# A change to a kernel

A Trainium2 kernel in raw Bass. Each change is traced through the code before it is run; then its result is given, and at the end why.

## The inputs

From the reference program:

~~~python
kernel_name = 'mk_gnn_ffn_d1_gnn_r8_0b0455'
~~~

The reference program's inputs, by name, type and shape:

~~~text
x: float32 [1250, 768]
src: int32 [20000]
dst: int32 [20000]
L0_gnn_W_fc: float32 [64, 64]
L0_gnn_attn_l: float32 [12, 64]
L0_gnn_attn_r: float32 [12, 64]
L0_gnn_W_res: float32 [64, 64]
L0_ffn_gate_w: float32 [32, 768]
L0_ffn_W1: float32 [32, 768, 256]
L0_ffn_b1: float32 [32, 256]
L0_ffn_W2: float32 [32, 256, 256]
L0_ffn_b2: float32 [32, 256]
L0_ffn_W3: float32 [32, 256, 256]
L0_ffn_b3: float32 [32, 256]
L0_ffn_Wl: float32 [32, 256, 768]
L0_ffn_bl: float32 [32, 768]
~~~

## The kernel

This version passes the check below. Parts that the changes do not touch are left out, as marked.

~~~python
from contextlib import ExitStack
import concourse.bass as bass
from concourse import mybir
ALU = mybir.AluOpType
ACT = mybir.ActivationFunctionType
AX = mybir.AxisListType
F32 = mybir.dt.float32
BF16 = mybir.dt.bfloat16
F16 = mybir.dt.float16
I32 = mybir.dt.int32
U32 = mybir.dt.uint32
RMAX = bass.bass_isa.ReduceOp.max
P = 128
SLOPE = 0.2
LN_EPS = 1e-5
WSLOTS = 4
BIAS1 = 0
BLEAD = 4
TRIOS = ((0, 3), (3, 6), (6, 9), (9, 10))
BT = 4
SLOTS = 16
APB = 10
MAX_RANGE = 60.0
FAR = 8192.0
GROUPS = (0, 43, 60, 74, 86, 96, 105, 113, 121, 129, 136, 142, 149, 155, 157)
class Chain:
    def __init__(self, eng, sem):
        self.eng, self.sem, self.n = eng, sem, 0
    def link(self, ins):
        ins.then_inc(self.sem, 1)
        self.n = self.n + 1
        self.eng.wait_ge(self.sem, self.n)
def at_col(a, i):
    return a[:, i:i + 1] if isinstance(i, int) else a[:, bass.ds(i, 1)]
def at_mid(a, i):
    return a[:, i] if isinstance(i, int) else a[:, bass.ds(i, 1)].squeeze(1)
def run(eng, n, body, chain=None, links=0, first=False):
    n0 = chain.n if chain else 0
    if first:
        body(0, False)
    with eng.Fori(int(first), n - 1) as q:
        if chain:
            chain.n = n0 + q * links
        body(q, False)
    if chain:
        chain.n = n0 + (n - 1) * links
    body(n - 1, True)
def gnn_moe_kernel(nc, x, src, dst, W_fc, attn_l, attn_r, W_res, gate_w,
                   W1, b1, W2, b2, W3, b3, Wl, bl, out, h2_dram, y_dram, res_dram):
    N, F = x.shape
    H, D = attn_l.shape
    E = src.shape[0]
    NX, _, HID = W1.shape
    NT = -(-N // P)
    NP = NT * P
    LAST = N - (NT - 1) * P
    C6 = F // P
    HC = HID // P
    ET = E // P
    EREM = E - ET * P
    NE = ET + 1
    ETP = 160
    ET1 = ETP - P
    D1 = D + 1
    DX = D + 2
    FX = H * DX
    HH = H // 2
    OT = 2 * N // P
    NG = len(GROUPS) - 1
    NB = -(-NE // BT)
    RB = SLOTS // BT
    assert NT == 10 and F == 768 and H == 12 and D == 64 and NX == 32 and HID == 256
    assert GROUPS[-1] == NE and EREM == 32 and NP - N <= P
    h_dram = nc.dram_tensor("edge_rows", (NP, FX), F32, kind="Internal").ap()
    dm_dram = nc.dram_tensor("dst_cols", (NE * P,), BF16, kind="Internal").ap()
    with ExitStack() as ctx:
        def sb(name, shape, dt=F32):
            return ctx.enter_context(nc.sbuf_tensor(name, shape, dt))
        def sem(name):
            return ctx.enter_context(nc.semaphore(name))
        banks = [ctx.enter_context(nc.psum_tensor(f"bank{i}", [P, 512], F32)) for i in range(6)]
        duo = ctx.enter_context(nc.psum_tensor("duo", [P, 2, 512], F32))
        def carve(mem, at_float, shape, dt=F32, parts=P):
            n = 1
# ... lines 85 to 89 left out
            if dt != F32:
                a = a.bitcast(dt)
            if len(shape) > 1:
                names = "abcd"[:len(shape)]
                a = a.rearrange(f"p ({' '.join(names)}) -> p {' '.join(names)}",
                                **{c: d for c, d in zip(names[:-1], shape)})
            return a
        xs = sb("xs", [P, NT * F])
        hres = sb("hres", [P, NT * F])
        ring = sb("ring", [P, SLOTS * FX])
        aggw = sb("aggw", [P, NT * H * D1 + 16 * HID])
        sm = sb("sm", [P, NE * H + NE * H // 2])
        ohr = sb("ohr", [P, SLOTS, P])
        base = xs[:, :].rearrange("p (t f) -> p t f", t=NT)
        hT = hres[:, :].rearrange("p (t c n) -> p t c n", t=NT, c=C6)
        G = ring[:, :].rearrange("p (s h e) -> p s h e", s=SLOTS, h=H)
# ... lines 106 to 109 left out
        wt = [duo[:, i, 0:BT * H].rearrange("p (s h) -> p s h", h=H) for i in range(2)]
# ... lines 111 to 134 left out
        def bias_bank(t, i):
            return banks[(4 + 2 * (t % 3) + i) % 6][:, 0:F // 2]
# ... lines 137 to 147 left out
        YR = 8
# ... lines 149 to 179 left out
        before = sb("before", [P, P], BF16)
        zeros = sb("zeros", [P, 1])
# ... lines 182 to 186 left out
        iota_p = sb("iota_p", [P, P], F16)
# ... lines 188 to 201 left out
        ndm = sb("ndm", [P, ETP])
# ... lines 203 to 228 left out
        sd = sb("sd", [P, 1])
# ... lines 230 to 282 left out
        oht_in = [sem(f"oht_in{i}") for i in range(4)]
        g_in = [sem(f"g_in{i}") for i in range(RB)]
        h2_out = [sem(f"h2_out{i}") for i in range(2)]
        w_in = [sem(f"w_in{i}") for i in range(WSLOTS)]
# ... lines 287 to 290 left out
        WE = 3 * NE
        WT = WE + 5 + WH * H
        WEND = W0 + NT * WT
        XS = 58
        X0, XK = XS + 4 * 2 * NT + 5, 20
        OC = [(0, 40), (40, 80), (80, 120), (120, NE)]
        AB = [(a, min(NE, a + APB)) for a in range(0, NE, APB)]
        SPRE = 8
        SBATCH = len(AB) - SPRE
        ZB = SBATCH + 2
        def sums_with(b):
            return range(SPRE + b, SPRE + b + 1) if b < SBATCH else ()
        def groups_by(b):
            return group_of(AB[sums_with(b)[-1]][1] - 1) + 1 if b < SBATCH else NG
        def group_of(j):
            return [g for g in range(NG) if GROUPS[g] <= j < GROUPS[g + 1]][0]
        def batch(b):
            return range(BT * b, min(NE, BT * b + BT))
        def batch_slots(b):
            k = BT * b % SLOTS
            return slice(k, k + len(batch(b)))
        def gathered(b):
            return sum(16 * len(batch(i)) for i in range(b % RB, b + 1, RB))
        def pair(g, i):
            return banks[2 + 2 * (g % 2) + i][:, 0:HH * D1].rearrange("p (h e) -> p h e", e=D1)
        block = ctx.enter_context(nc.Block())
        def rows(t):
            return LAST if t == NT - 1 else P
        def chunks(a, c):
            n = a.shape[-1] // P
            return a.rearrange("p (q c) -> p c q", c=n)[:, c, :]
        def part(a, c):
            return a[:, c * P:(c + 1) * P]
        def load_weight(tile, w_e, in_, c):
            if c == C6:
                return nc.sync.dma_start(tile.rearrange("p c m -> p (c m)"), w_e.rearrange("(p c) m -> p (c m)", p=P))                    .then_inc(in_, 16)
            return nc.sync.dma_start(tile, w_e.rearrange("(c p) m -> p c m", p=P)).then_inc(in_, 16)
        @block.sync
        def _(sp):
            def load_x(t):
                sp.dma_start(base[0:rows(t), t, :], x[t * P:t * P + rows(t), :]).then_inc(x_in[t], 16)
# ... lines 332 to 350 left out
            for t in range(NT):
# ... lines 352 to 354 left out
                sp.dma_start(h_dram[t * P:(t + 1) * P, :],
                             ring[:, t * FX:(t + 1) * FX]).then_inc(h_out, 16)
            def load_expert(e, s):
                for tile, w in ((w1s, W1), (w2s, W2), (w3s, W3), (wls, Wl)):
                    w_e = w[e] if isinstance(e, int) else w[bass.ds(e, 1), :, :].squeeze(0)
                    load_weight(tile[s], w_e, w_in[s], tile[s].shape[1])
# ... lines 361 to 398 left out
        def _(pool):
# ... lines 400 to 437 left out
            for k in range(NG):
                g.tensor_copy(first[:, k:k + 1], fd[:, GROUPS[k]:GROUPS[k] + 1]).then_inc(firsts_copied, 1)
            g.memset(dd[:, NE:ETP], 0.0).then_inc(firsts_copied, 1)
            pool.wait_ge(firsts_copied, NG + 1)
            for k in range(NG):
                g.tensor_scalar(dd[:, GROUPS[k]:GROUPS[k + 1]], sd_t[:, 1, GROUPS[k]:GROUPS[k + 1]],
                                first[:, k:k + 1], None, ALU.subtract).then_inc(dd_ready, 1)
            token_bound = pool.to_reg(NP - 1)
            row_bound = pool.to_reg(2 * NP - 1)
            pool.wait_ge(flag2_ready, 1)
            with pool.If(pool.value_load(flags[0:1, 1:2]) < 1):
                pool.wait_ge(si_ready, 1)
                pool.wait_ge(a2s_ready, 1)
                pool.wait_ge(h_out, 16 * NT)
                for j in range(NE):
                    if j >= SLOTS:
                        pool.wait_ge(edge_done, j - SLOTS + 1)
                    g.indirect_dma_start(ring[:, j % SLOTS * FX:(j % SLOTS + 1) * FX], None, h_dram,
                                         bass.IndirectOffsetOnAxis(si[:, j:j + 1], 0),
                                         bounds_check=token_bound, oob_is_err=False)\
                        .then_inc(g_in[j // BT % RB], 16)
            with pool.Else():
                g.iota(iota_n, pattern=[[1, NP]], base=0, channel_multiplier=0,
                       allow_small_or_imprecise_dtypes=True).then_inc(wide_iota, 1)
                pool.wait_ge(wide_step, WEND)
            def scale(t):
                g.tensor_tensor(agg4[:, t, :, 0:D], agg4[:, t, :, 0:D],
                                rden[:, t].unsqueeze(2).broadcast_to([P, H, D]), ALU.mult).then_inc(scaled, 1)
            def numbers(n):
                lo, hi = TRIOS[n]
                pool.wait_ge(m_ready, n + 1)
                pairs = [P, 2 * (hi - lo), 2, NX]
                g.tensor_tensor(slb[:, lo:hi].rearrange("p t k i n -> p (t k) i n"),
                                mk[:, lo:hi].rearrange("p t k n -> p (t k) n").unsqueeze(2).broadcast_to(pairs),
                                pid[:, lo:hi].rearrange("p t k i -> p (t k) i").unsqueeze(3).broadcast_to(pairs),
                                ALU.mult).then_inc(slb_ready, 1)
                g.tensor_tensor(ex[:, lo:hi, :], lg[:, lo:hi, :], mx8[:, lo:hi, 0:1].broadcast_to([P, hi - lo, NX]),
                                ALU.subtract).then_inc(ex_lg, 1)
            def one_hots(n):
                pool.wait_ge(rank_summed, n + 1)
                for t in range(*TRIOS[n]):
                    for k in range(2):
                        g.tensor_scalar(sla[:, t, k, :], iota_p[:, :], rank[:, t, k:k + 1], None, ALU.is_equal)\
                            .then_inc(sl_ready, 1)
            pool.wait_ge(rden_ready, 1)
# ... lines 483 to 495 left out
            def gather(e, b):
                ch.link(g.tensor_copy(gi[b][:, :], at_col(slot_g, e)))
                pool.sem_inc(gathers_begun, 1)
                g.indirect_dma_start(xg[b], None, h2_dram, bass.IndirectOffsetOnAxis(gi[b][:, 0:1], 0),
                                     bounds_check=token_bound, oob_is_err=False).then_inc(xg_in[b], 16)
            def scatter(e, b):
                ch.link(g.tensor_copy(so[b][:, :], at_col(slot_s, e)))
                pool.wait_ge(ya_ready, e + 1)
                pool.wait_ge(yd_ready, e + 1)
                pool.sem_inc(scatters_begun, 1)
                g.indirect_dma_start(y_dram, bass.IndirectOffsetOnAxis(so[b][:, 0:1], 0), ys[b], None,
                                     bounds_check=row_bound, oob_is_err=False).then_inc(y_out[b], 16)
# ... lines 508 to 517 left out
            def group(q, last):
                for s in range(WSLOTS):
                    e = q * WSLOTS + s
                    if not last:
                        pool.wait_ge(xg_turned, e + 1)
                        gather(e + WSLOTS, s)
                    pool.wait_ge(y_out[s % 2], q * 32 + 16 * (s // 2))
                    scatter(e, s % 2)
# ... lines 526 to 547 left out
        def _(dve):
# ... lines 549 to 551 left out
            def norm(t, xin, hout, var_ready, sd_ready, done):
                for i in range(2):
                    link(v.bn_stats(bns[:, i, :], xin[:, i * F // 2:(i + 1) * F // 2]))
                dve.wait_ge(done, t)
                link(v.bn_aggr(mv[:, :], bns[:, :, :]))
                v.tensor_scalar(ve[:, :], mv[:, 1:2], LN_EPS, None, ALU.add).then_inc(var_ready, 1)
                dve.wait_ge(sd_ready, t + 1)
                link(v.reciprocal(rstd[:, :], sd[:, :]))
                v.tensor_scalar(hout, xin if len(hout.shape) == 2 else xin.rearrange("p (q c) -> p q c", c=C6),
                                mv[:, 0:1], rstd[:, 0:1], ALU.subtract, ALU.mult).then_inc(done, 1)
            def norm1(t):
                dve.wait_ge(x_in[t], 16 if t < NT - 1 else 32)
                if t >= 2:
                    dve.wait_ge(h_turned, t - 1)
                norm(t, base[:, t], ht[t % 2], var1_ready, sd1_ready, h_ready)
            def compare(k):
                lo, hi = OC[k]
                dve.wait_ge(oht_in[k], 16)
                v.tensor_scalar(ohT[:, lo:hi, :], ohT[:, lo:hi, :], iota_c[:, 0:1], None, ALU.is_equal)\
                    .then_inc(oht_ready, 1)
            norm1(0)
            dve.wait_ge(edges_in, 16 * 6)
# ... lines 574 to 591 left out
            v.tensor_copy(bdx[:, :, 0:2 * D1:D1], bda[:, :, 0, :]).then_inc(bda_ready, 1)
            v.tensor_copy(bdx[:, :, 2 * D1:2 * DX], bda[:, :, 1, :]).then_inc(bda_ready, 1)
            dve.wait_ge(first_spread, 1)
            link(v.tensor_copy(fd[:, :], banks[1][:, 0:ETP]))
# ... lines 596 to 600 left out
            link(v.tensor_copy(dst_x[:, :], sd_t[:, 1, :]))
            for a in (ndm, dst_x):
                far = 1.0 if a is ndm else -1.0
                for lo, hi in ((EREM, 2 * EREM), (2 * EREM, P)):
                    v.memset(a[lo:hi, NE - 1:NE], far).then_inc(ndm_ready, 1)
            for t in range(3, NT):
                norm1(t)
                if t == NT - 2:
                    dve.wait_ge(const_ready, 1)
                    compare(0)
            compare(1)
            dve.wait_ge(dd_ready, NG)
            v.tensor_reduce(red[:, 2:3], dd[:, :], AX.X, ALU.max).then_inc(red_ready, 1)
            v.tensor_reduce(red[:, 3:4], dd[:, :], AX.X, ALU.min).then_inc(red_ready, 1)
            link(v.tensor_copy(first_i[:, :], first[:, :]))
            link(v.tensor_single_scalar(first_t[:, :], first_i[:, :], 7, ALU.logical_shift_right))
            link(v.tensor_copy(first_tf[:, :], first_t[:, :]))
            link(v.tensor_scalar(first_tf[:, :], first_tf[:, :], float(NT - 2), None, ALU.min))
            link(v.tensor_copy(first_t[:, :], first_tf[:, :]))
            link(v.scalar_tensor_tensor(first_r[:, :], first_tf[:, :], -float(P), first[:, :], ALU.mult, ALU.add))
            link(v.tensor_scalar(m0[:, :], first_r[:, :], iota_c[:, 0:1], None, ALU.is_le))
            link(v.tensor_scalar(m1[:, :], first_r[:, :], iota_c[:, 0:1], None, ALU.is_gt))
            compare(2)
            dve.wait_ge(small_turned, 1)
            v.tensor_copy(gateT[:, :, :], banks[1][:, 0:C6 * NX].rearrange("p (c n) -> p c n", c=C6))\
                .then_inc(smallT_ready, 1)
            v.tensor_copy(bT[:, :, :, :].rearrange("p k c n -> p (k c n)"),
                          banks[1][:, C6 * NX:C6 * NX + 3 * HC * NX]).then_inc(smallT_ready, 1)
            compare(3)
            dve.wait_ge(ft_ready, 4 * NT)
            v.tensor_reduce(red[:, 0:1], ftx[:, :, :, 0], AX.XY, ALU.max).then_inc(red_ready, 1)
            v.tensor_reduce(red[:, 1:2], ftx[:, :, :, 0], AX.XY, ALU.min).then_inc(red_ready, 1)
            a2 = a2x[:, :, :]
            link(v.tensor_copy(a2s[:, :, 0:H], a2))
            link(v.tensor_tensor(rest[:, :, :], a2, a2s[:, :, 0:H], ALU.subtract))
            link(v.tensor_copy(a2s[:, :, H:2 * H], rest[:, :, :]))
            link(v.tensor_tensor(a2s[:, :, 2 * H:3 * H], rest[:, :, :], a2s[:, :, H:2 * H], ALU.subtract))
            dve.wait_ge(red_turned, 1)
            for i, op in enumerate((ALU.max, ALU.min, ALU.max, ALU.min)):
                ins = v.tensor_reduce(r4[0:1, i:i + 1], banks[0][0:1, i * P:(i + 1) * P], AX.X, op)
            link(ins)
# ... lines 642 to 645 left out
            link(v.tensor_tensor(over[0:1, :], over[0:1, :], limit[0:1, :], ALU.is_gt))
            link(v.tensor_reduce(over1[0:1, :], over[0:1, :], AX.X, ALU.max))
            v.tensor_copy(flags[0:1, 1:2], over1[0:1, :]).then_inc(flag2_ready, 1)
            dve.wait_ge(top_spread, 1)
            link(v.tensor_copy(a_top[:, :], banks[1][:, 0:1]))
            link(v.tensor_scalar(m_all[:, :, :], a2, a_top[:, 0:1], None, ALU.add))
            v.scalar_tensor_tensor(a2s[:, :, 3 * H:4 * H], m_all[:, :, :], SLOPE, m_all[:, :, :], ALU.mult, ALU.max)\
                .then_inc(a2s_ready, 1)
            dve.wait_ge(a2s_ready, 1)
            dve.wait_ge(flag2_ready, 1)
            dve.wait_ge(ndm_ready, 4)
            def first_tile(g):
                return dve.value_load(first_t[0:1, g:g + 1], min_val=0, max_val=NT - 2)
            def prep(b, k):
                js = batch(b)
                zb = z[:, b % 2, 0:len(js), :]
                if k == 0:
                    dve.wait_ge(s_read, js[-1] // APB + 1)
                    dve.wait_ge(m_read, js[-1] // APB + 1)
                    dve.wait_ge(g_in[b % RB], gathered(b))
                    if b >= 2:
                        dve.wait_ge(w_ready, b - 1)
                    v.tensor_tensor(zb, s_dst[:, js[0]:js[-1] + 1, :], G[:, batch_slots(b), :, 0], ALU.add)\
                        .then_inc(z_ready2, 1)
                elif k == 1:
                    dve.wait_ge(z_ready2, 3 * b + 1)
                    v.scalar_tensor_tensor(zb, zb, SLOPE, zb, ALU.mult, ALU.max).then_inc(z_ready2, 1)
                elif k == 2:
                    dve.wait_ge(z_ready2, 3 * b + 2)
                    v.tensor_tensor(zb, zb, m_dst[:, js[0]:js[-1] + 1, :], ALU.subtract).then_inc(z_ready2, 1)
            def weigh(j):
                k = j % SLOTS
                w = wt[j // BT % 2][:, j % BT, :]
                v.tensor_tensor(G[:, k, :, 1:DX], G[:, k, :, 1:DX],
                                w.unsqueeze(2).broadcast_to([P, H, D1]), ALU.mult).then_inc(mult_done, 1)
            def add_group(g):
                t0 = first_tile(g)
                dve.wait_ge(edge_done, GROUPS[g + 1])
                if g:
                    dve.wait_ge(agg_added, 4 * g)
                for k, m in ((0, m0), (1, m1)):
                    for i in range(2):
                        a = agg4[:, bass.ds(t0 + k, 1), i * HH:(i + 1) * HH, :].squeeze(1)
                        v.scalar_tensor_tensor(a, pair(g, i), m[:, g:g + 1], a, ALU.mult, ALU.add)\
                            .then_inc(agg_added, 1)
            with dve.If(dve.value_load(flags[0:1, 1:2]) < 1):
                def select(g):
                    t0 = first_tile(g)
                    if g >= 2:
                        dve.wait_ge(sel_ready, 2 * g - 2)
                    v.tensor_scalar(half_sel[:, g % 2, :], at_mid(a2s, t0), m0[:, g:g + 1], None, ALU.mult)\
                        .then_inc(sel_ready, 1)
                    dve.wait_ge(sel_ready, 2 * g + 1)
                    v.scalar_tensor_tensor(sel[:, g, :], at_mid(a2s, t0 + 1), m1[:, g:g + 1], half_sel[:, g % 2, :],
                                           ALU.mult, ALU.add).then_inc(sel_ready, 1)
                def sums(k):
                    lo, hi = AB[k]
                    dve.wait_ge(s_done, k + 1)
                    v.tensor_reduce(s_dst[:, lo:hi, :],
                                    banks[k % 2][:, 0:4 * H * (hi - lo)]
                                    .rearrange("p (t k h) -> p t h k", k=4, h=H)[:, :, :, 0:3], AX.X, ALU.add)\
                        .then_inc(s_read, 1)
                select(0)
                for k in range(SPRE):
                    if k + 1 < groups_by(0):
                        select(k + 1)
                    sums(k)
                for k in range(3):
                    prep(0, k)
                done = 0
                for b in range(NB):
                    js = batch(b)
                    dve.wait_ge(w_ready, b + 1)
                    if b == 0:
                        for i in range(BT):
                            weigh(js[i])
                        for i in range(3):
                            prep(1, i)
                    else:
                        for i in range(BT):
                            if i < 3 and b + 1 < NB:
                                prep(b + 1, i)
                            if i < len(js):
                                weigh(js[i])
                    if b + 1 < SBATCH:
                        for g in range(groups_by(b), groups_by(b + 1)):
                            select(g)
                    for k in sums_with(b):
                        sums(k)
                    if b == ZB:
                        dve.wait_ge(agg_zeroed, 3)
                    while done < NG and GROUPS[done + 1] <= js[0] - 1:
                        assert b > ZB
                        add_group(done)
                        done += 1
# ... lines 741 to 744 left out
            with dve.Else():
                dve.wait_ge(h_out, 16 * NT)
                with dve.Fori(0, NT) as t:
                    n = t * WT + W0
                    dve.wait_ge(wide_iota, 1)
                    with dve.Fori(0, NE) as i:
                        dve.wait_ge(wide_step, n + i * 3)
                        v.tensor_scalar(ohs, iota_n, at_col(sd_t[:, 0, :], i), None, ALU.is_equal)\
# ... lines 753 to 764 left out
                    with dve.Fori(0, H) as h:
# ... lines 766 to 777 left out
                        dve.wait_ge(wide_step, c + 7)
                        v.tensor_reduce(m_row[:, :], p_row, AX.X, ALU.max).then_inc(wide_step, 1)
                        dve.wait_ge(wide_step, c + 8)
                        v.tensor_scalar(e_row, e_row, m_row[:, 0:1], 0.0, ALU.subtract, ALU.min)\
# ... lines 782 to 813 left out
            def norm2(t):
                dve.wait_ge(h2_ready, t)
                dve.wait_ge(sd2_ready, t + 1)
                link(v.reciprocal(rstd[:, :], sd2[:, t % 2:t % 2 + 1]))
                if t >= 2:
                    dve.wait_ge(h2_turned, t - 1)
                    dve.wait_ge(h2_out[t % 2], t // 2 * 16)
                v.tensor_scalar(xg[t % 2].rearrange("p (c q) -> p q c", c=C6),
                                base[:, t].rearrange("p (q c) -> p q c", c=C6),
                                nmean[:, t % 2:t % 2 + 1], rstd[:, 0:1], ALU.add, ALU.mult).then_inc(h2_ready, 1)
            def largest(t):
                dve.wait_ge(logits_read, t + 1)
                v.max(mx8[:, t, :], lg[:, t, :]).then_inc(maxed, 1)
                dve.wait_ge(maxed, t + 1)
                v.max_index(ix8[:, t, :], mx8[:, t, :], lg[:, t, :]).then_inc(maxed_index, 1)
            def choices(n):
                lo, hi = TRIOS[n]
                both = [P, 2 * (hi - lo), NX]
                dve.wait_ge(maxed_index, hi)
                link(v.tensor_copy(ixf[:, lo:hi, :], ix8[:, lo:hi, 0:2]))
                link(v.tensor_tensor(mk[:, lo:hi].rearrange("p t k n -> p (t k) n"),
                                     iota_x[:, :].unsqueeze(1).broadcast_to(both),
                                     ixf[:, lo:hi, :].rearrange("p t k -> p (t k)").unsqueeze(2).broadcast_to(both),
                                     ALU.is_equal))
                if hi == NT:
                    link(v.tensor_scalar(mk[:, NT - 1], mk[:, NT - 1], valid[:, 0:1], None, ALU.mult))
                v.tensor_tensor(msum[:, lo:hi, :], mk[:, lo:hi, 0, :], mk[:, lo:hi, 1, :], ALU.add).then_inc(m_ready, 1)
            def positions(n):
                lo, hi = TRIOS[n]
                m = hi - lo
                dve.wait_ge(rank_done, n + 1)
                link(v.tensor_tensor(rkm[:, 0:m], mk[:, lo:hi],
                                     banks[5][:, lo * NX:hi * NX].rearrange("p (t n) -> p t n", n=NX).unsqueeze(2)
                                     .broadcast_to([P, m, 2, NX]), ALU.mult))
                ins = v.tensor_reduce(rank[:, lo:hi, :].rearrange("p t k -> p (t k)"),
                                      rkm[:, 0:m].rearrange("p t k n -> p (t k) n"), AX.X, ALU.add)
                ins.then_inc(rank_summed, 1)
            def one_hots(n):
                dve.wait_ge(rank_summed, n + 1)
                for t in range(*TRIOS[n]):
                    for k in range(2):
                        v.tensor_scalar(sla[:, t, k, :], iota_p[:, :], rank[:, t, k:k + 1], None, ALU.is_equal)\
                            .then_inc(sl_last, 1)
# ... lines 857 to 916 left out
            def slot_weights():
                dve.wait_ge(slw_done, 1)
                link(v.tensor_copy(slot_v[:, 1, :], banks[4][:, 0:NX]))
                for i in range(1, 3):
                    link(v.tensor_tensor(slot_v[:, 1, :], slot_v[:, 1, :], banks[4][:, i * NX:(i + 1) * NX], ALU.add))
                dve.sem_inc(slots_ready, 1)
            def add_biases(ts):
                for t in ts:
                    dve.wait_ge(bias_done, t + 1)
                    for i in range(2):
                        v.tensor_tensor(base[:, t, i * F // 2:(i + 1) * F // 2],
                                        base[:, t, i * F // 2:(i + 1) * F // 2], bias_bank(t, i), ALU.add)\
                            .then_inc(base_ready, 1)
            def turn(e, b):
                dve.wait_ge(xg_turned, e + 1)
                v.tensor_copy(xgT[b][:, 3:6, :], duo[:, 1, 0:3 * P].rearrange("p (c n) -> p c n", c=3))\
                    .then_inc(xgT_d, 1)
# ... lines 934 to 951 left out
                def then(ins):
                    ins.then_inc(extra_step, 1)
                    step[0] += 1
                    dve.wait_ge(extra_step, step[0])
# ... lines 956 to 1034 left out
        def _(act):
# ... lines 1036 to 1049 left out
            def deviation(t, var_ready, sd_ready):
                act.wait_ge(var_ready, t + 1)
                a.activation(sd[:, :], ve[:, :], ACT.Sqrt).then_inc(sd_ready, 1)
            def turned(t):
                act.wait_ge(h_turned, t + 1)
                for i in range(2):
                    a.activation(hT[:, t, 3 * i:3 * i + 3, :],
                                 duo[:, i, 0:3 * P].rearrange("p (c n) -> p c n", c=3), ACT.Copy)\
                        .then_inc(hT_ready, 1)
            def rows_out(t):
                act.wait_ge(ft_done, t + 1)
                for i in range(2):
                    cols = banks[2 + 2 * (t % 2) + i][:, 0:FX // 2].rearrange("p (c n) -> p c n", c=C6 // 2)
                    a.activation(ftx[:, t, HH * i:HH * (i + 1), 0:D1].rearrange("p (c b) e -> p c b e", b=2),
                                 cols[:, :, 0:2 * D1].rearrange("p c (b e) -> p c b e", b=2), ACT.Copy)\
                        .then_inc(ft_ready, 1)
                    a.activation(a2x[:, t, HH * i:HH * (i + 1)].rearrange("p (c b) -> p c b", b=2),
                                 cols[:, :, 2 * D1:2 * DX], ACT.Copy).then_inc(ft_ready, 1)
            deviation(0, var1_ready, sd1_ready)
            for t in range(NT):
                if t + 1 < NT:
                    deviation(t + 1, var1_ready, sd1_ready)
                turned(t)
                if t >= 1:
                    rows_out(t - 1)
            rows_out(NT - 1)
            def one_hot(b):
                if b >= RB:
                    act.wait_ge(edge_done, BT * (b - RB + 1))
                js = batch(b)
                for j in js:
                    a.activation(ohr[:, j % SLOTS, :], iota_p[:, :], ACT.Abs, bias=ndm[:, j:j + 1])\
                        .then_inc(oh_made, 1)
                act.wait_ge(oh_made, js[-1] + 1)
                a.activation(ohr[:, batch_slots(b), :], ohr[:, batch_slots(b), :], ACT.Relu, scale=-1.0,
                             bias=ones_f[:, 0:1]).then_inc(oh_ready, 1)
            def weights(b):
                js = batch(b)
                act.wait_ge(z_ready2, 3 * b + 3)
                if b >= 2:
                    act.wait_ge(mult_done, BT * (b - 1))
                a.activation(wt[b % 2][:, 0:len(js), :], z[:, b % 2, 0:len(js), :], ACT.Exp).then_inc(w_ready, 1)
            act.wait_ge(const_ready, 1)
            act.wait_ge(flag2_ready, 1)
            with act.If(act.value_load(flags[0:1, 1:2]) < 1):
                act.wait_ge(ndm_ready, 4)
                def bound(k):
                    lo, hi = AB[k]
                    act.wait_ge(s_read, k + 1)
                    a.activation(m_dst[:, lo:hi, :],
                                 banks[k % 2][:, 0:4 * H * (hi - lo)]
                                 .rearrange("p (t k h) -> p t k h", k=4, h=H)[:, :, 3, :], ACT.Copy)\
                        .then_inc(m_read, 1)
                for b in range(2):
                    one_hot(b)
                for k in range(SPRE):
                    bound(k)
                weights(0)
                for b in range(NB):
                    if b + 1 < NB:
                        weights(b + 1)
                    for k in sums_with(b):
                        bound(k)
                    if b + 2 < NB:
# ... lines 1114 to 1116 left out
                    if SBATCH - 1 <= b < SBATCH + 2:
                        n = NT * H * D1 // 3
                        z0 = n * (b - SBATCH + 1)
                        a.activation(aggw[:, z0:z0 + n], zeros[:, :].broadcast_to([P, n]), ACT.Copy)\
                            .then_inc(agg_zeroed, 1)
            with act.Else():
# ... lines 1123 to 1126 left out
                with act.Fori(0, NT) as t:
                    with act.Fori(0, H) as h:
# ... lines 1129 to 1132 left out
                        act.wait_ge(wide_step, c + 9)
                        a.activation(e_row, e_row, ACT.Exp).then_inc(wide_step, 1)
            def deviation2(t):
                act.wait_ge(mean2_ready, t + 1)
                a.activation(agg4[:, t, :, 0:D], base[:, t].rearrange("p (h e) -> p h e", e=D), ACT.Square,
                             bias=nmean[:, t % 2:t % 2 + 1], accum_out=sq[:, t % 2:t % 2 + 1]).then_inc(sq_ready, 1)
                act.wait_ge(sq_ready, t + 1)
                a.activation(sd2[:, t % 2:t % 2 + 1], sq[:, t % 2:t % 2 + 1], ACT.Sqrt, bias=eps[:, 0:1],
                             scale=1.0 / F).then_inc(sd2_ready, 1)
            deviation2(0)
            def logits(t):
                act.wait_ge(logits_done, t + 1)
                a.activation(lg[:, t, :], banks[4][:, NX * (t % 2):NX * (t % 2 + 1)], ACT.Copy).then_inc(logits_read, 1)
# ... lines 1146 to 1159 left out
            act.wait_ge(ex_in, 2)
            a.activation(ex[:, :, :], ex[:, :, :], ACT.Exp).then_inc(ex_made, 1)
            a.activation(ex1[:, :], ex1[:, :], ACT.Exp).then_inc(ex_made, 1)
            act.wait_ge(ex_made, 2)
            act.sem_inc(ex_ready, 1)
            def turn(e, b):
                act.wait_ge(xg_turned, e + 1)
                a.activation(xgT[b][:, 0:3, :], duo[:, 0, 0:3 * P].rearrange("p (c n) -> p c n", c=3), ACT.Copy)\
                    .then_inc(xgT_a, 1)
            def gelu1(e, b):
                for m in range(HC):
                    act.wait_ge(l1_done, e * 2 + (m + 1))
                    a.activation(hid[0][b][:, m, :], banks[m][:, 0:P], ACT.Gelu,
                                 bias=at_col(bT[:, 0, m, :], e)).then_inc(g1_ready, 1)
            def group(q, last):
                for s in range(WSLOTS):
                    e, b = q * WSLOTS + s, s % 2
                    more = not (last and s == WSLOTS - 1)
                    for m in range(HC):
                        act.wait_ge(l2_done, e * 2 + (m + 1))
                        a.activation(hid[1][b][:, m, :], banks[2 + m][:, 0:P], ACT.Gelu,
                                     bias=at_col(bT[:, 1, m, :], e)).then_inc(g2_ready, 1)
                    if more:
                        gelu1(e + 1, 1 - b)
# ... lines 1184 to 1196 left out
            with act.If(act.value_load(flags[0:1, 2:3]) > 0):
                with act.Fori(0, OT) as j:
# ... lines 1199 to 1201 left out
                    for k in range(2):
                        act.wait_ge(extra_step, n + (6 if k == 0 else 9))
                        for m in range(HC):
                            a.activation(hid[k][0][:, m, :], banks[2 * k + m][:, 0:P], ACT.Gelu,
                                         bias=at_col(bT[:, k, m, :], e)).then_inc(extra_step, 1)
            act.wait_ge(gm_turned, 1)
            for i in range(3):
# ... lines 1209 to 1211 left out
        def _(pe):
            T = nc.tensor
# ... lines 1214 to 1228 left out
            def transposes(tile, done):
                for c in range(C6):
                    ins = T.transpose(duo[:, c // 3, P * (c % 3):P * (c % 3) + P],
                                      tile(c), ident[:, :])
                ins.then_inc(done, 1)
            def turn1(t):
                pe.wait_ge(h_ready, t + 1)
                if t:
                    pe.wait_ge(hT_ready, 2 * t)
                transposes(lambda c: ht[t % 2][:, c * P:(c + 1) * P], h_turned)
            turn1(0)
            pe.wait_ge(bda_ready, 3)
            for t in range(NT):
# ... lines 1242 to 1256 left out
                for c in range(C6):
                    n = 2 * DX * (c % 3)
                    ins = T.matmul(banks[2 + 2 * (t % 2) + c // 3][:, n:n + 2 * DX], hT[:, t, c, :], bdx[:, c, :],
                                   start=True, stop=True)
                ins.then_inc(ft_done, 1)
            pe.wait_ge(red_ready, 4)
            for i in range(4):
                ins = T.transpose(banks[0][0:1, i * P:(i + 1) * P], red[:, i:i + 1], ident[:, :])
            ins.then_inc(red_turned, 1)
            pe.wait_ge(smallT_ready, 2)
            pe.wait_ge(top_ready, 1)
            T.matmul(banks[1][:, 0:1], ones_f[0:1, :], r4[0:1, 0:1], start=True, stop=True).then_inc(top_spread, 1)
            pe.wait_ge(flag2_ready, 1)
            pe.wait_ge(a2s_ready, 1)
            with pe.If(pe.value_load(flags[0:1, 1:2]) < 1):
                pe.wait_ge(oht_ready, len(OC))
                def spread(k):
                    lo, hi = AB[k]
                    if k >= 2:
                        pe.wait_ge(m_read, k - 1)
                    for j in range(lo, hi):
                        g = group_of(j)
                        if j == lo or j == GROUPS[g]:
                            pe.wait_ge(sel_ready, 2 * g + 2)
                        n = 4 * H * (j - lo)
                        ins = T.matmul(banks[k % 2][:, n:n + 4 * H], ohT[:, j, :], sel[:, g, :],
                                       start=True, stop=True)
                    ins.then_inc(s_done, 1)
                for k in range(SPRE):
                    spread(k)
                for j in range(NE):
                    g = group_of(j)
                    if j % BT == 0:
                        for k in sums_with(j // BT):
                            spread(k)
                        pe.wait_ge(oh_ready, j // BT + 1)
                    if j == GROUPS[g] and g >= 2:
                        pe.wait_ge(agg_added, 4 * (g - 1))
                    pe.wait_ge(mult_done, j + 1)
                    for i in range(2):
                        ins = T.matmul(pair(g, i), ohr[:, j % SLOTS, :], G[:, j % SLOTS, i * HH:(i + 1) * HH, 1:DX],
                                       start=(j == GROUPS[g]), stop=(j == GROUPS[g + 1] - 1))
                    ins.then_inc(edge_done, 1)
            with pe.Else():
                for t in range(NT):
                    ins = T.transpose(banks[t // 4][0:H, P * (t % 4):P * (t % 4) + P], ftx[:, t, :, 0], ident[:, :])
                ins.then_inc(wide_step, 1)
                def count(i, n, at_start, at_stop):
                    pe.wait_ge(wide_step, n + i * 3 + 2)
                    for k in range(3):
                        m = min(512, NP - 512 * k)
                        ins = T.matmul(banks[k][:, 0:m], ohd, ohs[:, 512 * k:512 * k + m],
                                       start=at_start, stop=at_stop)
                    ins.then_inc(wide_step, 1)
                with pe.Fori(0, NT) as t:
                    n = t * WT + W0
                    count(0, n, True, False)
                    with pe.Fori(1, NE - 1) as i:
                        count(i, n, False, False)
                    count(NE - 1, n, False, True)
                    n = n + WE
                    with pe.Fori(0, H) as h:
                        c = n + h * WH + 5
                        pe.wait_ge(wide_step, c + 1)
                        for i in range(3):
                            m = min(512, NP - 512 * i)
                            ins = T.matmul(banks[3 + i][:, 0:m], ones_f[0:H, :], a1m[:, 512 * i:512 * i + m],
                                           start=True, stop=True)
# ... lines 1325 to 1338 left out
            def residual(t):
                if t >= 2:
                    pe.wait_ge(summed, 2 * t - 2)
                for c in range(C6):
                    n = P * (c % 3)
                    ins = T.matmul(banks[2 * (t % 2) + c // 3][:, n:n + P], hT[:, t, c, :], bd1[:, :],
                                   start=True, stop=True)
                ins.then_inc(res_done, 1)
            def turn2(t):
                pe.wait_ge(h2_ready, t + 1)
                if t:
                    pe.wait_ge(h2T_ready, 2 * t)
                transposes(lambda c: part(xg[t % 2], c), h2_turned)
            def ranks(n):
                pe.wait_ge(m_ready, n + 1)
                if n:
                    pe.wait_ge(rank_summed, n)
                for t in range(*TRIOS[n]):
                    T.matmul(banks[5][:, t * NX:(t + 1) * NX], before[:, :], msum[:, t, :], start=(t == 0), stop=True,
                             skip_group_check=True)
                    ins = T.matmul(banks[5][:, (t + 1) * NX:(NT + 1) * NX], ones_b[:, :],
                                   msum[:, t, :].unsqueeze(1).broadcast_to([P, NT - t, NX]), start=(t == 0), stop=True,
                                   skip_group_check=True)
                ins.then_inc(rank_done, 1)
# ... lines 1363 to 1378 left out
            def gates(t):
                pe.wait_ge(h2T_ready, t * 2 + 2)
                if t:
                    pe.wait_ge(logits_read, t)
                for c in range(C6):
                    ins = T.matmul(banks[4][:, NX * (t % 2):NX * (t % 2 + 1)], xgT[t % 2][:, c, :], gateT[:, c, :],
                                   start=(c == 0), stop=(c == C6 - 1))
                ins.then_inc(logits_done, 1)
# ... lines 1387 to 1406 left out
            def biases(ts):
                for t in ts:
                    if t >= 3:
                        pe.wait_ge(base_ready, 2 * (t - 2))
                    for i in range(2):
                        ins = T.matmul(bias_bank(t, i), gmT[:, t * P:(t + 1) * P],
                                       bln[:, i * F // 2:(i + 1) * F // 2], start=True, stop=True)
                    ins.then_inc(bias_done, 1)
            def turn(e, q, s):
                pe.wait_ge(xg_in[s], q * 16 + 16)
                pe.wait_ge(xgT_a, e)
                pe.wait_ge(xgT_d, e)
                transposes(lambda c: part(xg[s], c), xg_turned)
            def layer1(e, s, b, m, q):
                if m == 0:
                    pe.wait_ge(w_in[s], q * 64 + 64)
                    pe.wait_ge(xgT_a, e + 1)
                    pe.wait_ge(xgT_d, e + 1)
                pe.wait_ge(g1_ready, e * 2 + (m - 1) if not isinstance(e, int) or e > 0 else 0)
                for c in range(C6):
                    ins = T.matmul(banks[m][:, 0:P], part(w1s[s][:, c, :], m), xgT[b][:, c, :],
                                   start=(c == 0), stop=(c == C6 - 1))
                ins.then_inc(l1_done, 1)
            def layer(w, xin, done):
                for m in range(HC):
                    for c in range(HC):
                        ins = T.matmul(banks[2 + m][:, 0:P], part(w[:, c, :], m), xin[:, c, :],
                                       start=(c == 0), stop=(c == HC - 1))
                    ins.then_inc(done, 1)
# ... lines 1436 to 1514 left out
_INS = ['x', 'src', 'dst', 'L0_gnn_W_fc', 'L0_gnn_attn_l', 'L0_gnn_attn_r', 'L0_gnn_W_res', 'L0_ffn_gate_w',
        'L0_ffn_W1', 'L0_ffn_b1', 'L0_ffn_W2', 'L0_ffn_b2', 'L0_ffn_W3', 'L0_ffn_b3', 'L0_ffn_Wl', 'L0_ffn_bl']
def kernel(**inputs):
# ... lines 1518 to 1523 left out
    for name in _INS:
        a = _np.ascontiguousarray(inputs[name])
        arrays[f"in_{name}"] = a
        args.append(nc.dram_tensor(f"in_{name}", a.shape, _mybir.dt.from_np(a.dtype), kind="ExternalInput").ap())
    n, f = inputs['x'].shape
    padded = -(-n // 128) * 128
    out = nc.dram_tensor("out", (n, f), _mybir.dt.float32, kind="ExternalOutput").ap()
    h2 = nc.dram_tensor("h2", (padded, f), _mybir.dt.float32, kind="Internal").ap()
    y = nc.dram_tensor("y", (2 * padded, f), _mybir.dt.float32, kind="Internal").ap()
    res = nc.dram_tensor("res", (padded, f), _mybir.dt.float32, kind="Internal").ap()
# ... lines 1534 to 1537 left out
~~~

## The check

Each version is built for the chip and then run in the instruction-level simulator with its race detector on. The run must end, and the outputs must be finite and agree with the reference within bounds. A version can fail by a data race, a semaphore race, a deadlock, NaN or inf, wrong values, a read of memory that it has not written, or a refusal by the build. The simulator fills memory that was never written with NaN and refuses most reads of bytes that still belong to an earlier tile.

## Change 1, to the kernel above

~~~diff
--- before.py
+++ after.py
@@ -69,7 +69,7 @@
     NG = len(GROUPS) - 1
     NB = -(-NE // BT)
     RB = SLOTS // BT
-    assert NT == 10 and F == 768 and H == 12 and D == 64 and NX == 32 and HID == 256
+    assert NE % BT == 1 and NT == 10 and F == 768 and H == 12 and D == 64 and NX == 32 and HID == 256
     assert GROUPS[-1] == NE and EREM == 32 and NP - N <= P
     h_dram = nc.dram_tensor("edge_rows", (NP, FX), F32, kind="Internal").ap()
     dm_dram = nc.dram_tensor("dst_cols", (NE * P,), BF16, kind="Internal").ap()
@@ -305,9 +305,13 @@
         def group_of(j):
             return [g for g in range(NG) if GROUPS[g] <= j < GROUPS[g + 1]][0]
         def batch(b):
-            return range(BT * b, min(NE, BT * b + BT))
+            return range(max(0, BT * b - BT + 1), BT * b + 1)
+        def batch_of(j):
+            return (j + BT - 1) // BT
+        def slot(j):
+            return (j + BT - 1) % SLOTS
         def batch_slots(b):
-            k = BT * b % SLOTS
+            k = slot(batch(b)[0])
             return slice(k, k + len(batch(b)))
         def gathered(b):
             return sum(16 * len(batch(i)) for i in range(b % RB, b + 1, RB))
@@ -450,12 +454,12 @@
                 pool.wait_ge(a2s_ready, 1)
                 pool.wait_ge(h_out, 16 * NT)
                 for j in range(NE):
-                    if j >= SLOTS:
-                        pool.wait_ge(edge_done, j - SLOTS + 1)
-                    g.indirect_dma_start(ring[:, j % SLOTS * FX:(j % SLOTS + 1) * FX], None, h_dram,
+                    if j >= SLOTS - BT + 1:
+                        pool.wait_ge(edge_done, max(1, j - SLOTS + 1))
+                    g.indirect_dma_start(ring[:, slot(j) * FX:(slot(j) + 1) * FX], None, h_dram,
                                          bass.IndirectOffsetOnAxis(si[:, j:j + 1], 0),
                                          bounds_check=token_bound, oob_is_err=False)\
-                        .then_inc(g_in[j // BT % RB], 16)
+                        .then_inc(g_in[batch_of(j) % RB], 16)
             with pool.Else():
                 g.iota(iota_n, pattern=[[1, NP]], base=0, channel_multiplier=0,
                        allow_small_or_imprecise_dtypes=True).then_inc(wide_iota, 1)
@@ -626,7 +630,6 @@
                 .then_inc(smallT_ready, 1)
             v.tensor_copy(bT[:, :, :, :].rearrange("p k c n -> p (k c n)"),
                           banks[1][:, C6 * NX:C6 * NX + 3 * HC * NX]).then_inc(smallT_ready, 1)
-            compare(3)
             dve.wait_ge(ft_ready, 4 * NT)
             v.tensor_reduce(red[:, 0:1], ftx[:, :, :, 0], AX.XY, ALU.max).then_inc(red_ready, 1)
             v.tensor_reduce(red[:, 1:2], ftx[:, :, :, 0], AX.XY, ALU.min).then_inc(red_ready, 1)
@@ -674,8 +677,8 @@
                     dve.wait_ge(z_ready2, 3 * b + 2)
                     v.tensor_tensor(zb, zb, m_dst[:, js[0]:js[-1] + 1, :], ALU.subtract).then_inc(z_ready2, 1)
             def weigh(j):
-                k = j % SLOTS
-                w = wt[j // BT % 2][:, j % BT, :]
+                k = slot(j)
+                w = wt[batch_of(j) % 2][:, j - batch(batch_of(j))[0], :]
                 v.tensor_tensor(G[:, k, :, 1:DX], G[:, k, :, 1:DX],
                                 w.unsqueeze(2).broadcast_to([P, H, D1]), ALU.mult).then_inc(mult_done, 1)
             def add_group(g):
@@ -717,10 +720,10 @@
                     js = batch(b)
                     dve.wait_ge(w_ready, b + 1)
                     if b == 0:
-                        for i in range(BT):
-                            weigh(js[i])
+                        weigh(js[0])
                         for i in range(3):
                             prep(1, i)
+                        compare(3)
                     else:
                         for i in range(BT):
                             if i < 3 and b + 1 < NB:
@@ -1075,10 +1078,10 @@
             rows_out(NT - 1)
             def one_hot(b):
                 if b >= RB:
-                    act.wait_ge(edge_done, BT * (b - RB + 1))
+                    act.wait_ge(edge_done, batch(b - RB)[-1] + 1)
                 js = batch(b)
                 for j in js:
-                    a.activation(ohr[:, j % SLOTS, :], iota_p[:, :], ACT.Abs, bias=ndm[:, j:j + 1])\
+                    a.activation(ohr[:, slot(j), :], iota_p[:, :], ACT.Abs, bias=ndm[:, j:j + 1])\
                         .then_inc(oh_made, 1)
                 act.wait_ge(oh_made, js[-1] + 1)
                 a.activation(ohr[:, batch_slots(b), :], ohr[:, batch_slots(b), :], ACT.Relu, scale=-1.0,
@@ -1087,9 +1090,10 @@
                 js = batch(b)
                 act.wait_ge(z_ready2, 3 * b + 3)
                 if b >= 2:
-                    act.wait_ge(mult_done, BT * (b - 1))
+                    act.wait_ge(mult_done, batch(b - 2)[-1] + 1)
                 a.activation(wt[b % 2][:, 0:len(js), :], z[:, b % 2, 0:len(js), :], ACT.Exp).then_inc(w_ready, 1)
             act.wait_ge(const_ready, 1)
+            a.activation(sd[:, :], zeros[:, :], ACT.Exp)
             act.wait_ge(flag2_ready, 1)
             with act.If(act.value_load(flags[0:1, 1:2]) < 1):
                 act.wait_ge(ndm_ready, 4)
@@ -1269,9 +1273,11 @@
             pe.wait_ge(flag2_ready, 1)
             pe.wait_ge(a2s_ready, 1)
             with pe.If(pe.value_load(flags[0:1, 1:2]) < 1):
-                pe.wait_ge(oht_ready, len(OC))
+                pe.wait_ge(oht_ready, len(OC) - 1)
                 def spread(k):
                     lo, hi = AB[k]
+                    if hi > OC[-1][0]:
+                        pe.wait_ge(oht_ready, len(OC))
                     if k >= 2:
                         pe.wait_ge(m_read, k - 1)
                     for j in range(lo, hi):
@@ -1286,15 +1292,15 @@
                     spread(k)
                 for j in range(NE):
                     g = group_of(j)
-                    if j % BT == 0:
-                        for k in sums_with(j // BT):
+                    if j == batch(batch_of(j))[0]:
+                        for k in sums_with(batch_of(j)):
                             spread(k)
-                        pe.wait_ge(oh_ready, j // BT + 1)
+                        pe.wait_ge(oh_ready, batch_of(j) + 1)
                     if j == GROUPS[g] and g >= 2:
                         pe.wait_ge(agg_added, 4 * (g - 1))
                     pe.wait_ge(mult_done, j + 1)
                     for i in range(2):
-                        ins = T.matmul(pair(g, i), ohr[:, j % SLOTS, :], G[:, j % SLOTS, i * HH:(i + 1) * HH, 1:DX],
+                        ins = T.matmul(pair(g, i), ohr[:, slot(j), :], G[:, slot(j), i * HH:(i + 1) * HH, 1:DX],
                                        start=(j == GROUPS[g]), stop=(j == GROUPS[g + 1] - 1))
                     ins.then_inc(edge_done, 1)
             with pe.Else():
~~~

### Trace

1. Hunks in order.
   - Assert: adds `NE % BT == 1`.
   - `batch`, new `batch_of`, new `slot`, and `batch_slots`: the short batch moves from the end to the front.
   - Pool gather: ring slot, `edge_done` wait, choice of `g_in`.
   - DVE prologue: `compare(3)` removed (`oht_in[3]`, `ohT[:,120:157]`, `oht_ready`).
   - `weigh`: index into `G` and `wt` (the `duo` banks).
   - DVE `b == 0`: one `weigh`, then `prep(1, ·)`, then `compare(3)`.
   - ACT `one_hot` and `weights`: slots, `edge_done` and `mult_done` waits.
   - ACT: a new Exp from `zeros` into `sd`.
   - PE: `oht_ready` waits split, batch start test, slots in the matmul.

2. Partition of the edges. NE = 157 by `GROUPS[-1] == NE`, and 157 % 4 = 1, so the assert holds. NB = 40. batch(0) = {0}, batch(1) = 1..4, batch(20) = 77..80, batch(39) = 153..156. Every edge is covered once. `batch_of`: 0→0, 1→1, 4→1, 5→2, 156→39. These match.

3. Slots. slot(0) = 3, slot(1) = 4, slot(12) = 15, slot(13) = 0, slot(16) = 3, slot(156) = 159 % 16 = 15. A batch starts at 4b % 16 for b ≥ 1, so `slice(k, k + len)` never wraps. batch_slots(0) = slice(3, 4). All are in bounds.

4. Does a gather overwrite a slot in use? Edge 16 goes to slot 3, last used by edge 0, and waits `edge_done` 1. Edge 17 goes to slot 4, used by edge 1, and waits 2. Edge 156 waits 141, and its predecessor is edge 140. Edges 13, 14 and 15 take slots 0..2, which no earlier edge used; the stores from `ring` into `h_dram` are finished by `pool.wait_ge(h_out, 16 * NT)`.

5. Could an increment of batch 4 satisfy the wait of batch 0 on `g_in[0]`? DVE waits for 16 for batch 0, then 16 + 64 = 80 for batch 4. Edge 13 is issued only after `edge_done` 1, which needs `mult_done` 1, which follows the DVE wait for 16. That is what `max(1, j - SLOTS + 1)` provides. For `g_in[1]`, edge 17 waits `edge_done` 2, after DVE waited for 64. The Trainium skill's DMA page says only the full count means landed; each wait asks for the full total, and no two rounds on one semaphore overlap.

6. `one_hot`. b = 4 waits batch(0)[-1] + 1 = 1, and slot 3 was edge 0's. b = 5 waits 5, and slots 4..7 were edges 1..4's. b = 39 waits batch(35)[-1] + 1 = 141. The `oh_made` counts are 1, 5, 9, ..., 157, equal to js[-1] + 1. PE waits `oh_ready` batch_of(j) + 1 at each batch's first edge. Consistent.

7. `weights` and `weigh`. weights(0) writes `wt[0][:, 0:1]`; weigh(0) reads index 0. weights(2) waits `mult_done` 1, the only reader of wt[0] so far. weights(3) waits 5, weights(39) waits batch(37)[-1] + 1 = 149. ACT writes one `duo` bank for b+1 while DVE reads the other for b, so no bank collision arises. `z` reuse keeps `w_ready` b - 1. At b = 39 all four `weigh` calls run, so `mult_done` reaches 157.

8. `compare(3)`. After the move it has no link but increments `oht_ready`. PE first waits 3. Spreads 0..11 end at edge 120 or lower, and `OC[-1][0]` is 120, so they read only slices of compares 0..2. spread(12) covers 120..130, and 130 > 120 makes it wait 4. It runs at PE batch 4; DVE issues compare(3) in iteration 0, after prep(1), whose gathers of edges 1..4 wait on no edge. No cycle. Increments come from one in-order engine.

9. Can the zeroing of `aggw` on ACT meet `ohT`, if carved there? Zeroing begins at ACT b = 7 after bound(15), which waits `s_read` 16, hence `s_done` 16, hence PE past every spread and past `oht_ready` 4. Ordered under any carving.

10. Spread schedule. PE batch b performs spread(8 + b) before its matmuls. For b = 1 that is now at j = 1: it waits `m_read` 8, from bound(7) in the prologue. For b = 2, at j = 5, it waits `m_read` 9; bound(8) follows sums(8) in DVE iteration 0, which needs spread(8), already issued at j = 0. selects for groups 0..4 precede. It closes.

11. Group additions. The condition is GROUPS[done+1] ≤ 4b - 4. Group 0 ends at 43, so b = 12 > ZB = 10 and the assert holds. Could PE and DVE block each other? A new gather at DVE iteration b needs `edge_done` at most 4b - 11, so a PE blocked there stands at GROUPS[g] ≤ 4b - 12. It needs group g - 2, with end below 4b - 12, already added by iteration b - 1, whose limit is 4b - 8. ACT's one_hot(b+2) needs 4b - 7, blocked start ≤ 4b - 8, while iteration b's limit is 4b - 4. Both are safe.

12. Loop end. At b = 39 the limit is 152, so groups 0..11 are added. PE at edge 155 (g = 13) waits `agg_added` 48, which is those twelve. Groups 12 and 13 remain for the lines after the loop, which are left out; formerly only group 13 remained. Not decidable from print.

13. The new Exp. `sd` was last read by the reciprocal of norm(9). ACT has passed `h_turned` 10, which follows `h_ready` 10, which follows that linked reciprocal. This also orders the earlier ACT write of `sd`. `norm2` reads `sd2`, not `sd`. The result is 1, finite. `zeros` is read just after `const_ready`; its writer is left out, and earlier code read it only after `flag2_ready` too. The name suggests it is among the constants; some risk stays. An SBUF [P,1] pair is legal on ScalarE.

14. The wide branch no longer runs compare(3) nor waits `oht_in[3]`. Printed wide code reads `sd_t` rather than `ohT`. Any later reuse of those bytes there is unseen.

15. Later reuse of ring or `ohr` slots: slots 13..15 now have last users 154..156, not 141..143. Any consumer that waits for all edges is unaffected; the sync lines that load over them are left out.

16. Weighing. No printed line yields a fault. The riskiest new access is the gather of edges 13..16 with its shared `g_in[0]`, closed by `pool.wait_ge(edge_done, max(1, j - SLOTS + 1))`; next is the late compare(3), closed by the `oht_ready` wait in `spread`. The residue lies in the writer of `zeros` and in reuse of slots. The forecast is a pass.

Verdict before the run: it passes the check (chance of passing: 82 in 100).

### Result

The version passed the check.

## Why change 1 passed

A near version failed with a semaphore race:

~~~text
SemaphoreRace: DVE (I-1388) waits for semaphore $230 g_in0 >= 16, which can be met by Pool (I-380) (incremented it to 16) and also by Pool (I-395) (incremented it to 64): on hardware the wait may pass after either.
~~~

From that version to this one:

~~~diff
--- before.py
+++ after.py
@@ -455,6 +455,6 @@
                 pool.wait_ge(h_out, 16 * NT)
                 for j in range(NE):
-                    if j >= SLOTS:
-                        pool.wait_ge(edge_done, j - SLOTS + 1)
+                    if j >= SLOTS - BT + 1:
+                        pool.wait_ge(edge_done, max(1, j - SLOTS + 1))
                     g.indirect_dma_start(ring[:, slot(j) * FX:(slot(j) + 1) * FX], None, h_dram,
                                          bass.IndirectOffsetOnAxis(si[:, j:j + 1], 0),
@@ -716,5 +716,4 @@
                 for k in range(3):
                     prep(0, k)
-                compare(3)
                 done = 0
                 for b in range(NB):
@@ -725,4 +724,5 @@
                         for i in range(3):
                             prep(1, i)
+                        compare(3)
                     else:
                         for i in range(BT):
~~~

The most fragile place is `g_in[0]`, which batch 0 (edge 0 alone) shares with batch 4 (edges 13..16). DVE waits for `gathered(0)` = 16.

The near version kept `if j >= SLOTS`, so edges 13, 14 and 15 were gathered into slots 0..2 with no wait. Their increments go to `g_in[batch_of(j) % RB]`, index 0, and raise it to 16 + 3·16 = 64. That matches the message: I-380 is likely edge 0 and I-395 likely edge 15. Either could meet DVE's `>= 16`. Edge 16 already waited there for `edge_done` 1.

This version tests `j >= SLOTS - BT + 1`, which is 13, and waits `max(1, j - SLOTS + 1)` = 1. `edge_done` 1 needs `mult_done` 1, so it needs `weigh(0)`, which DVE issues after its wait for 16. The slots were free, so this wait protects the count, not the data.

The rule comes from the message, and the DMA page supports it: each engine's part adds 1, so two DMAs in flight on one semaphore can fill a count before the first has landed. The near version's effect on a chip is not run.

The trace in hindsight. The forecast was right. Step 5 decided it: it asked whether batch 4 could satisfy batch 0's wait and closed it with `max(1, j - SLOTS + 1)`, the line that the near version lacks. Its counts 16, 80 and 64 recompute.



Step 12 stopped at the left-out lines after the loop for groups 12 and 13. Step 13 leaned on the name `zeros` for its unseen writer. Steps 14 and 15 left later reuse of the `ohT` bytes and the ring slots open. The pass settles these doubts for the path that the check's inputs took; the printed text does not show the wide branch being run.

To carry over. When a regrouping gives a semaphore's first round a shorter batch, check that each DMA of the next round on that semaphore waits for something after the first round's wait, or after the increments that this wait counts, even where its destination slot is still free.
